# Layer-0 input path rebuilt: on-chip row transposes in place of a second state load, per-layer weight semaphores, PE warm-up matmuls, and an earlier, staggered weight split

A Trainium2 kernel in raw Bass, reviewed for correctness before it was run.

## The reference

~~~python
import numpy as np
import jax
import jax.numpy as jnp
def _softmax(x, axis=-1):
    return jax.nn.softmax(x, axis=axis)
def _gelu(x):
    return jax.nn.gelu(x, approximate=True)
def _silu(x):
    return jax.nn.silu(x)
def _sigmoid(x):
    return jax.nn.sigmoid(x)
def _layernorm(x, axis=-1, eps=1e-05):
    m = jnp.mean(x, axis=axis, keepdims=True)
    v = jnp.var(x, axis=axis, keepdims=True)
    return (x - m) / jnp.sqrt(v + eps)
def _scatter_add(tgt, idx, src, axis=0):
    return tgt.at[idx].add(src)
def _segment_sum(src, seg, n):
    return jax.ops.segment_sum(src, seg, n)
kernel_name = 'mk_rec_standalone_d1_rec_r8_596371'
def setup_inputs(seed: int=0):
    np.random.seed(seed)
    _w = jnp.asarray
    def _rec_inputs():
        import jax
        import jax.numpy as jnp
        _rk = jax.random.key(seed)
        r_state = -0.000928989 + 1.00043 * jax.random.normal(jax.random.fold_in(_rk, 1), (2048, 256), jnp.float32)
        r_token = jax.random.randint(jax.random.fold_in(_rk, 2), (2048,), 49, 31986, jnp.int32)
        return (r_state, r_token)
    r_state, r_token = _rec_inputs()
    def _L0_rec_setup():
        import jax, jax.numpy as jnp
        import numpy as np
        VOCAB = 4000
        HIDDEN = 256
        NLAYERS = 6
        BATCH = 512
        key = jax.random.key(seed)
        k1, k2, k3, k4 = jax.random.split(key, 4)
        state = jax.random.normal(k1, (BATCH, HIDDEN), dtype=jnp.float32)
        token = jax.random.randint(k2, (BATCH,), 0, VOCAB, dtype=jnp.int32)
        ih = jax.random.normal(k3, (NLAYERS, VOCAB, HIDDEN), dtype=jnp.float32) * 0.02
        hh = jax.random.normal(k4, (NLAYERS, HIDDEN, HIDDEN), dtype=jnp.float32) * 0.02
        return {'state': state, 'token': token, 'ih': ih, 'hh': hh}
    _L0_rec_all = _L0_rec_setup()
    _L0_rec_in = {k: v for k, v in _L0_rec_all.items() if k in ('ih', 'hh')}
    del _L0_rec_all
    return {'r_state': r_state, 'r_token': r_token, 'L0_rec_ih': _L0_rec_in['ih'], 'L0_rec_hh': _L0_rec_in['hh']}
def reference(r_state, r_token, L0_rec_ih, L0_rec_hh):
    import jax
    import jax.numpy as jnp
    def _L0_rec_ref(state, token, ih, hh):
        import jax, jax.numpy as jnp
        import numpy as np
        VOCAB = 4000
        HIDDEN = 256
        NLAYERS = 6
        BATCH = 512
        n_layers = ih.shape[0]
        for i in range(n_layers):
            gate = ih[i][token]
            state = jnp.tanh(state + jnp.matmul(state, hh[i]) * gate)
        return state
    y = _L0_rec_ref(r_state, r_token, L0_rec_ih, L0_rec_hh)
    return y
_drawn_inputs = setup_inputs
def setup_inputs(seed=0):
    import zlib
    import numpy as np
    out = dict(_drawn_inputs(seed))
    spreads = {}
    factors = {'L0_rec_ih': 3.854, 'L0_rec_hh': 3.835}
    for name, (base, spread) in spreads.items():
        noise = np.random.default_rng([zlib.crc32(name.encode()), seed]).standard_normal(out[name].shape)
        drawn = base * np.exp(spread * noise) if base else spread * noise
        out[name] = jnp.asarray(drawn.astype(out[name].dtype))
    for name, factor in factors.items():
        out[name] = (out[name] * factor).astype(out[name].dtype)
    return out
~~~

## The kernel before

This version passed the check below.

~~~python
import concourse.bass as bass
from concourse import mybir
from contextlib import ExitStack
def gated_recurrence(nc, state_rows, state_cols, token, gates_first, gates_mid, gates_late, weights, out):
    fp32, fp16 = mybir.dt.float32, mybir.dt.float16
    i32, u32 = mybir.dt.int32, mybir.dt.uint32
    ALU = mybir.AluOpType
    ACT = mybir.ActivationFunctionType
    P = 128
    ROWS, HID = state_rows.shape
    LAYERS = weights.shape[0]
    VOCAB = gates_mid.shape[0]
    TILES = ROWS // P
    PAIR = 2
    PAIRS = TILES // PAIR
    KC = HID // P
    WIDE = PAIR * HID
    CHUNKS = [(0, 1), (1, 3), (3, LAYERS)]
    TABLES = [gates_first, gates_mid, gates_late]
    LAST = LAYERS - 1
    LOOPS = [(1, 3), (3, LAST)]
    LAG = 3
    NMM, NTR, NU = 4, 2, 4
    POOL_ADDS = {3: (0, 1, 2, 3, 4, 5, 6, 7), LAST: (0, 2, 4, 6)}
    SPLIT = LAYERS - 1
    TOP = 14
    STATE_SCALE = float(2 ** 15)
    MANTISSA, BIAS = 23, 127
    def pool_adds(layer):
        for first, chosen in POOL_ADDS.items():
            if layer == first or (first < LAST and first <= layer < LAST):
                return chosen
        return ()
    with ExitStack() as ctx:
        def sb(name, shape, dt):
            return ctx.enter_context(nc.sbuf_tensor(name, shape, dt))
        def sem(name):
            return ctx.enter_context(nc.semaphore(name))
        state = sb("state", [P, TILES, HID], fp32)
        first_cols = sb("first_cols", [P, KC, ROWS], fp32)
        head = sb("head", [P, PAIRS, KC, PAIR * P], fp16)
        rest = sb("rest", [P, PAIRS, KC, PAIR * P], fp16)
        gates = sb("gates", [P, TILES, LAYERS, HID], fp32)
        sums = sb("sums", [P, NU, PAIR, HID], fp32)
        w_full = sb("w_full", [P, LAYERS, KC * HID], fp32)
        w_head = sb("w_head", [P, SPLIT, KC * HID], fp16)
        w_rest = sb("w_rest", [P, SPLIT, KC * HID], fp16)
        w_abs = sb("w_abs", [P, KC * HID], fp32)
        w_sum = sb("w_sum", [P, SPLIT], fp32)
        w_total = sb("w_total", [P, SPLIT], fp32)
        w_expo = sb("w_expo", [P, SPLIT], i32)
        w_up = sb("w_up", [P, SPLIT], i32)
        w_down = sb("w_down", [P, SPLIT], i32)
        ones = sb("ones", [P, P], fp32)
        ident = sb("ident", [P, P], fp32)
        tok = sb("tok", [P, TILES], i32)
        wrap = sb("wrap", [P, TILES], fp32)
        tok_wrapped = sb("tok_wrapped", [P, TILES], fp32)
        index = sb("index", [P, TILES], u32)
        products = [ctx.enter_context(nc.psum_tensor(f"products{i}", [P, PAIR, HID], fp32)) for i in range(NMM)]
        turned = [ctx.enter_context(nc.psum_tensor(f"turned{i}", [P, KC, PAIR * P], fp32)) for i in range(NTR)]
        totals = ctx.enter_context(nc.psum_tensor("totals", [P, SPLIT], fp32))
        tok_in = sem("tok_in")
        w_first_in = sem("w_first_in")
        w_split_in = sem("w_split_in")
        cols_in = [sem(f"cols_in{q}") for q in range(PAIRS)]
        rows_in = [sem(f"rows_in{q}") for q in range(PAIRS)]
        gates_in = [[sem(f"gates{c}_in{q}") for q in range(PAIRS)] for c in range(len(CHUNKS))]
        ident_zero = sem("ident_zero")
        ident_ready = sem("ident_ready")
        ones_ready = sem("ones_ready")
        index_steps = sem("index_steps")
        scale_steps = sem("scale_steps")
        w_sum_ready = sem("w_sum_ready")
        total_ready = sem("total_ready")
        w_head_ready = sem("w_head_ready")
        w_rest_ready = sem("w_rest_ready")
        product_ready = sem("product_ready")
        gated_ready = sem("gated_ready")
        vector_added = sem("vector_added")
        pool_added = sem("pool_added")
        state_ready = sem("state_ready")
        turned_ready = sem("turned_ready")
        head_ready = sem("head_ready")
        rest_ready = sem("rest_ready")
        stored = sem("stored")
        INDEX_STEPS = 3
        SCALE_STEPS = 4
        def pair_rows(t, q):
            return t[:, PAIR * q:PAIR * (q + 1), :]
        block = ctx.enter_context(nc.Block())
        class Layer:
            def __init__(self, at, low):
                self.at, self.low = at, low
            def count(self, per_layer, before):
                return self.at * per_layer + before
            def adds(self, q, pool):
                def made(l, upto=PAIRS):
                    return sum((p in pool_adds(l)) == pool for p in range(upto))
                base = sum(made(l) for l in range(self.low))
                here = made(self.low, q + 1)
                if isinstance(self.at, int):
                    return base + here
                return self.at * made(self.low) + (base - self.low * made(self.low) + here)
        def layers(eng, step):
            step(Layer(0, 0))
            for lo, hi in LOOPS:
                with eng.Fori(lo, hi) as at:
                    step(Layer(at, lo))
            step(Layer(LAST, LAST))
        @block.sync
        def _(sp):
            sp.dma_start(tok[:, :], token.rearrange("(p t) -> p t", t=TILES)).then_inc(tok_in, 16)
            sp.dma_start(w_full[:, 0, :].rearrange("p (c n) -> p c n", c=KC),
                         weights[0].rearrange("(c p) n -> p c n", c=KC)).then_inc(w_first_in, 16)
            rows_v = state_rows.rearrange("(p t) h -> p t h", t=TILES)
            cols_v = state_cols.rearrange("(c k) r -> k c r", c=KC)
            for q in range(PAIRS):
                cols = slice(q * PAIR * P, (q + 1) * PAIR * P)
                sp.dma_start(first_cols[:, :, cols], cols_v[:, :, cols]).then_inc(cols_in[q], 16)
                sp.dma_start(pair_rows(state, q), pair_rows(rows_v, q)).then_inc(rows_in[q], 16)
                if q == 1:
                    for l in range(1, LAYERS):
                        sp.dma_start(w_full[:, l, :].rearrange("p (c n) -> p c n", c=KC),
                                     weights[l].rearrange("(c p) n -> p c n", c=KC)).then_inc(w_split_in, 16)
            out_v = out.rearrange("(p t) h -> p t h", t=TILES)
            for q in range(PAIRS):
                sp.wait_ge(state_ready, LAST * PAIRS + q + 1)
                sp.dma_start(pair_rows(out_v, q), pair_rows(state, q)).then_inc(stored, 16)
            sp.wait_ge(stored, 16 * PAIRS)
        @block.gpsimd
        def _(pool):
            nc.gpsimd.memset(ident[:, :], 0.0).then_inc(ident_zero, 1)
            nc.gpsimd.memset(ones[:, :], 1.0).then_inc(ones_ready, 1)
            pool.wait_ge(ident_zero, 1)
            nc.gpsimd.affine_select(out=ident[:, :], in_=ident[:, :], compare_op=ALU.not_equal, fill=1.0,
                                    base=0, pattern=[[-1, P]], channel_multiplier=1).then_inc(ident_ready, 1)
            pool.wait_ge(index_steps, INDEX_STEPS)
            for c, (lo, hi) in enumerate(CHUNKS):
                for t in range(TILES):
                    pool.indirect_dma_start(
                        gates[:, t, lo:hi, :].rearrange("p l h -> p (l h)"), None, TABLES[c],
                        bass.IndirectOffsetOnAxis(ap=index[:, t:t + 1], axis=0),
                    ).then_inc(gates_in[c][t // PAIR], 16)
            def step(layer):
                for q in pool_adds(layer.low):
                    pool.wait_ge(gated_ready, layer.count(PAIRS, q + 1))
                    nc.gpsimd.tensor_tensor(sums[:, q % NU], sums[:, q % NU], pair_rows(state, q),
                                            ALU.add).then_inc(pool_added, 1)
            for lo, hi in LOOPS:
                if pool_adds(lo):
                    with pool.Fori(lo, hi) as at:
                        step(Layer(at, lo))
            step(Layer(LAST, LAST))
        @block.tensor
        def _(pe):
            def product(layer, q):
                bank = products[q % NMM]
                if layer.low == 0:
                    pe.wait_ge(cols_in[q], 16)
                    if q == 0:
                        pe.wait_ge(w_first_in, 16)
                else:
                    pe.wait_ge(rest_ready, layer.count(PAIRS, q + 1 - PAIRS))
                if layer.low > 0 or q >= NMM:
                    pe.wait_ge(gated_ready, layer.count(PAIRS, q + 1 - NMM))
                for j in range(PAIR):
                    if layer.low == 0:
                        for k in range(KC):
                            cols = (PAIR * q + j) * P
                            last = nc.tensor.matmul(bank[:, j, :], first_cols[:, k, cols:cols + P],
                                                    w_full[:, 0, k * HID:(k + 1) * HID],
                                                    start=(k == 0), stop=(k == KC - 1))
                        continue
                    terms = [(s, w, k) for k in range(KC) for s, w in ((head, w_head), (head, w_rest), (rest, w_head))]
                    for n, (s, w, k) in enumerate(terms):
                        cut = bass.ds((layer.at - 1) * (KC * HID) + k * HID, HID)
                        last = nc.tensor.matmul(bank[:, j, :], s[:, q, k, j * P:(j + 1) * P],
                                                w[:, :, :].rearrange("p l n -> p (l n)")[:, cut],
                                                start=(n == 0), stop=(n == len(terms) - 1))
                last.then_inc(product_ready, 1)
            def turn(layer, q):
                pe.wait_ge(state_ready, layer.count(PAIRS, q + 1))
                if layer.low > 0 or q >= NTR:
                    pe.wait_ge(rest_ready, layer.count(PAIRS, q + 1 - NTR))
                for j in range(PAIR):
                    for k in range(KC):
                        last = nc.tensor.transpose(turned[q % NTR][:, k, j * P:(j + 1) * P],
                                                   state[:, PAIR * q + j, k * P:(k + 1) * P], ident[:, :])
                last.then_inc(turned_ready, 1)
            pe.wait_ge(ident_ready, 1)
            def step(layer):
                for q in range(PAIRS):
                    product(layer, q)
                    if q >= LAG and layer.low < LAST:
                        turn(layer, q - LAG)
                    elif q < LAG and layer.low > 0:
                        turn(Layer(layer.at - 1, max(layer.low - 1, 0)), PAIRS + q - LAG)
                    if layer.low == 0 and q == 5:
                        pe.wait_ge(ones_ready, 1)
                        pe.wait_ge(w_sum_ready, SPLIT)
                        nc.tensor.matmul(totals[:, :], ones[:, :], w_sum[:, :],
                                         start=True, stop=True).then_inc(total_ready, 1)
                if layer.low == 0:
                    pe.wait_ge(w_rest_ready, SPLIT)
            layers(pe, step)
        @block.scalar
        def _(act):
            def make_head(layer, q):
                act.wait_ge(turned_ready, layer.count(PAIRS, q + 1))
                nc.scalar.activation(head[:, q], turned[q % NTR][:, :, :], ACT.Copy,
                                     scale=STATE_SCALE).then_inc(head_ready, 1)
            def new_state(layer, q):
                if q in pool_adds(layer.low):
                    act.wait_ge(pool_added, layer.adds(q, True))
                else:
                    act.wait_ge(vector_added, layer.adds(q, False))
                nc.scalar.activation(pair_rows(state, q), sums[:, q % NU], ACT.Tanh).then_inc(state_ready, 1)
            def step(layer):
                for q in range(PAIRS):
                    if q >= LAG and layer.low < LAST:
                        make_head(layer, q - LAG)
                    elif q < LAG and layer.low > 0:
                        make_head(Layer(layer.at - 1, max(layer.low - 1, 0)), PAIRS + q - LAG)
                    new_state(layer, q)
                    if layer.low == 0 and q < SPLIT:
                        if q == 0:
                            act.wait_ge(w_split_in, 16 * SPLIT)
                        if q >= 1:
                            act.wait_ge(w_sum_ready, q)
                        nc.scalar.activation(w_abs[:, :], w_full[:, 1 + q, :], ACT.Abs,
                                             accum_out=w_sum[:, q:q + 1]).then_inc(w_sum_ready, 1)
                    if layer.low == 0 and q == PAIRS - 1:
                        act.wait_ge(scale_steps, SCALE_STEPS)
                        for l in range(SPLIT):
                            nc.scalar.activation(w_head[:, l, :], w_full[:, 1 + l, :], ACT.Copy,
                                                 scale=w_up[:, l:l + 1].bitcast(fp32)).then_inc(w_head_ready, 1)
            layers(act, step)
        @block.vector
        def _(dve):
            dve.wait_ge(tok_in, 16)
            nc.vector.tensor_scalar(wrap[:, :], tok[:, :], 0.0, float(VOCAB), ALU.is_lt,
                                    ALU.mult).then_inc(index_steps, 1)
            dve.wait_ge(index_steps, 1)
            nc.vector.tensor_tensor(tok_wrapped[:, :], tok[:, :], wrap[:, :], ALU.add).then_inc(index_steps, 1)
            dve.wait_ge(index_steps, 2)
            nc.vector.tensor_scalar(index[:, :], tok_wrapped[:, :], 0.0, float(VOCAB - 1), ALU.max,
                                    ALU.min).then_inc(index_steps, 1)
            def gated(layer, q):
                dve.wait_ge(product_ready, layer.count(PAIRS, q + 1))
                chunk = [c for c, (lo, hi) in enumerate(CHUNKS) if lo <= layer.low < hi][0]
                dve.wait_ge(gates_in[chunk][q], 16 * PAIR)
                if layer.low > 0 or q >= NU:
                    dve.wait_ge(state_ready, layer.count(PAIRS, q + 1 - NU))
                g = gates[:, PAIR * q:PAIR * (q + 1), layer.at, :] if isinstance(layer.at, int) else \
                    gates[:, PAIR * q:PAIR * (q + 1), :, :].rearrange("p t l h -> p t (l h)")[:, :, bass.ds(layer.at * HID, HID)]
                if layer.low == 0:
                    nc.vector.tensor_tensor(sums[:, q % NU], products[q % NMM][:, :, :], g,
                                            ALU.mult).then_inc(gated_ready, 1)
                else:
                    down = w_down[:, :].bitcast(fp32)[:, bass.ds(layer.at - 1, 1)]
                    nc.vector.scalar_tensor_tensor(out=sums[:, q % NU], in0=products[q % NMM][:, :, :], scalar=down,
                                                   in1=g, op0=ALU.mult, op1=ALU.mult).then_inc(gated_ready, 1)
            def add_state(layer, q):
                dve.wait_ge(gated_ready, layer.count(PAIRS, q + 1))
                if layer.low == 0:
                    dve.wait_ge(rows_in[q], 16)
                nc.vector.tensor_tensor(sums[:, q % NU], sums[:, q % NU], pair_rows(state, q),
                                        ALU.add).then_inc(vector_added, 1)
            def make_rest(layer, q):
                dve.wait_ge(head_ready, layer.count(PAIRS, q + 1))
                nc.vector.scalar_tensor_tensor(out=rest[:, q], in0=turned[q % NTR][:, :, :], scalar=STATE_SCALE,
                                               in1=head[:, q], op0=ALU.mult,
                                               op1=ALU.subtract).then_inc(rest_ready, 1)
            REST_LAG = LAG + 1
            def scales():
                dve.wait_ge(total_ready, 1)
                nc.vector.tensor_scalar(w_total[:, :], totals[:, :], 2.0 ** -90, None,
                                        ALU.max).then_inc(scale_steps, 1)
                dve.wait_ge(scale_steps, 1)
                nc.vector.tensor_scalar(w_expo[:, :], w_total[:, :].bitcast(i32), 0x7F800000, None,
                                        ALU.bitwise_and).then_inc(scale_steps, 1)
                dve.wait_ge(scale_steps, 2)
                nc.vector.tensor_scalar(w_up[:, :], w_expo[:, :], -1.0, float((2 * BIAS + TOP) << MANTISSA),
                                        ALU.mult, ALU.add).then_inc(scale_steps, 1)
                nc.vector.tensor_scalar(w_down[:, :], w_expo[:, :], -float((TOP + 15) << MANTISSA), None,
                                        ALU.add).then_inc(scale_steps, 1)
            def step(layer):
                for q in range(PAIRS):
                    gated(layer, q)
                    if q >= REST_LAG and layer.low < LAST:
                        make_rest(layer, q - REST_LAG)
                    elif q < REST_LAG and layer.low > 0:
                        make_rest(Layer(layer.at - 1, max(layer.low - 1, 0)), PAIRS + q - REST_LAG)
                    if q not in pool_adds(layer.low):
                        add_state(layer, q)
                    if layer.low == 0 and q == 6:
                        scales()
                    if layer.low == 0 and q == PAIRS - 1:
                        dve.wait_ge(scale_steps, SCALE_STEPS)
                        for l in range(SPLIT):
                            dve.wait_ge(w_head_ready, l + 1)
                            nc.vector.scalar_tensor_tensor(
                                out=w_rest[:, l, :], in0=w_full[:, 1 + l, :], scalar=w_up[:, l:l + 1].bitcast(fp32),
                                in1=w_head[:, l, :], op0=ALU.mult, op1=ALU.subtract).then_inc(w_rest_ready, 1)
            layers(dve, step)
def kernel(**inputs):
    import numpy as _np
    import concourse.bacc as _bacc
    from concourse import mybir as _mybir
    from concourse.bass_utils import run_bass_kernel_spmd as _run
    state = _np.asarray(inputs["r_state"])
    token = _np.asarray(inputs["r_token"])
    ih = _np.asarray(inputs["L0_rec_ih"])
    hh = _np.asarray(inputs["L0_rec_hh"])
    rows, hid = state.shape
    layers, vocab, _ = ih.shape
    def together(lo, hi):
        return ih[lo:hi].transpose(1, 0, 2).reshape(vocab, (hi - lo) * hid)
    host = {
        "state_rows": state,
        "state_cols": state.reshape(128, rows // 128, hid).transpose(2, 1, 0).reshape(hid, rows),
        "token": token,
        "gates_first": together(0, 1),
        "gates_mid": together(1, 3),
        "gates_late": together(3, layers),
        "weights": hh,
    }
    nc = _bacc.Bacc("TRN2", target_bir_lowering=False, num_devices=1)
    arrays, args = {}, []
    for name, a in host.items():
        a = _np.ascontiguousarray(a)
        arrays[f"in_{name}"] = a
        args.append(nc.dram_tensor(f"in_{name}", a.shape, _mybir.dt.from_np(a.dtype), kind="ExternalInput").ap())
    args.append(nc.dram_tensor("out_0", (rows, hid), _mybir.dt.float32, kind="ExternalOutput").ap())
    gated_recurrence(nc, *args)
    r = _run(nc, [arrays], core_ids=[0])
    return r.results[0]["out_0"]
~~~

## The change

The kernel stops loading the state twice. The row layout that layer 0's addition needs is now produced on the PE by transposing the already loaded `first_cols` into a new PSUM bank, `first_rows`, which VectorE adds directly. The weight DMAs are spread between the column loads with one semaphore each. The fp16 split of the weights starts at pair 6, and the PE waits per layer for just the weights it is about to use. Nine matmuls of `ones` by `ones` keep the PE busy while the first data arrive.

~~~diff
--- before.py
+++ after.py
@@ -1,14 +1,14 @@
 import concourse.bass as bass
 from concourse import mybir
 from contextlib import ExitStack
-def gated_recurrence(nc, state_rows, state_cols, token, gates_first, gates_mid, gates_late, weights, out):
+def gated_recurrence(nc, state_cols, token, gates_first, gates_mid, gates_late, weights, out):
     fp32, fp16 = mybir.dt.float32, mybir.dt.float16
     i32, u32 = mybir.dt.int32, mybir.dt.uint32
     ALU = mybir.AluOpType
     ACT = mybir.ActivationFunctionType
     P = 128
-    ROWS, HID = state_rows.shape
+    HID, ROWS = state_cols.shape
     LAYERS = weights.shape[0]
     VOCAB = gates_mid.shape[0]
     TILES = ROWS // P
     PAIR = 2
@@ -21,8 +21,11 @@
     LOOPS = [(1, 3), (3, LAST)]
     LAG = 3
     NMM, NTR, NU = 4, 2, 4
     POOL_ADDS = {3: (0, 1, 2, 3, 4, 5, 6, 7), LAST: (0, 2, 4, 6)}
+    WARM = 9
+    TOTAL_AT = 5
+    SPLIT_AT = {6: (0, 1, 2), 7: (3, 4)}
     SPLIT = LAYERS - 1
     TOP = 14
     STATE_SCALE = float(2 ** 15)
     MANTISSA, BIAS = 23, 127
@@ -58,14 +61,15 @@
         tok_wrapped = sb("tok_wrapped", [P, TILES], fp32)
         index = sb("index", [P, TILES], u32)
         products = [ctx.enter_context(nc.psum_tensor(f"products{i}", [P, PAIR, HID], fp32)) for i in range(NMM)]
         turned = [ctx.enter_context(nc.psum_tensor(f"turned{i}", [P, KC, PAIR * P], fp32)) for i in range(NTR)]
-        totals = ctx.enter_context(nc.psum_tensor("totals", [P, SPLIT], fp32))
+        first_rows = ctx.enter_context(nc.psum_tensor("first_rows", [P, PAIR, HID], fp32))
+        totals = ctx.enter_context(nc.psum_tensor("totals", [P, P], fp32))
         tok_in = sem("tok_in")
         w_first_in = sem("w_first_in")
-        w_split_in = sem("w_split_in")
+        w_split_in = [sem(f"w_split_in{l}") for l in range(SPLIT)]
         cols_in = [sem(f"cols_in{q}") for q in range(PAIRS)]
-        rows_in = [sem(f"rows_in{q}") for q in range(PAIRS)]
+        rows_ready = sem("rows_ready")
         gates_in = [[sem(f"gates{c}_in{q}") for q in range(PAIRS)] for c in range(len(CHUNKS))]
         ident_zero = sem("ident_zero")
         ident_ready = sem("ident_ready")
         ones_ready = sem("ones_ready")
@@ -110,29 +114,27 @@
             step(Layer(LAST, LAST))
         @block.sync
         def _(sp):
             sp.dma_start(tok[:, :], token.rearrange("(p t) -> p t", t=TILES)).then_inc(tok_in, 16)
-            sp.dma_start(w_full[:, 0, :].rearrange("p (c n) -> p c n", c=KC),
-                         weights[0].rearrange("(c p) n -> p c n", c=KC)).then_inc(w_first_in, 16)
-            rows_v = state_rows.rearrange("(p t) h -> p t h", t=TILES)
             cols_v = state_cols.rearrange("(c k) r -> k c r", c=KC)
             for q in range(PAIRS):
                 cols = slice(q * PAIR * P, (q + 1) * PAIR * P)
                 sp.dma_start(first_cols[:, :, cols], cols_v[:, :, cols]).then_inc(cols_in[q], 16)
-                sp.dma_start(pair_rows(state, q), pair_rows(rows_v, q)).then_inc(rows_in[q], 16)
-                if q == 1:
-                    for l in range(1, LAYERS):
-                        sp.dma_start(w_full[:, l, :].rearrange("p (c n) -> p c n", c=KC),
-                                     weights[l].rearrange("(c p) n -> p c n", c=KC)).then_inc(w_split_in, 16)
+                if q == 0:
+                    sp.dma_start(w_full[:, 0, :].rearrange("p (c n) -> p c n", c=KC),
+                                 weights[0].rearrange("(c p) n -> p c n", c=KC)).then_inc(w_first_in, 16)
+                elif q < LAYERS:
+                    sp.dma_start(w_full[:, q, :].rearrange("p (c n) -> p c n", c=KC),
+                                 weights[q].rearrange("(c p) n -> p c n", c=KC)).then_inc(w_split_in[q - 1], 16)
             out_v = out.rearrange("(p t) h -> p t h", t=TILES)
             for q in range(PAIRS):
                 sp.wait_ge(state_ready, LAST * PAIRS + q + 1)
                 sp.dma_start(pair_rows(out_v, q), pair_rows(state, q)).then_inc(stored, 16)
             sp.wait_ge(stored, 16 * PAIRS)
         @block.gpsimd
         def _(pool):
+            nc.gpsimd.memset(ones[:, :], 1.0).then_inc(ones_ready, 1)
             nc.gpsimd.memset(ident[:, :], 0.0).then_inc(ident_zero, 1)
-            nc.gpsimd.memset(ones[:, :], 1.0).then_inc(ones_ready, 1)
             pool.wait_ge(ident_zero, 1)
             nc.gpsimd.affine_select(out=ident[:, :], in_=ident[:, :], compare_op=ALU.not_equal, fill=1.0,
                                     base=0, pattern=[[-1, P]], channel_multiplier=1).then_inc(ident_ready, 1)
             pool.wait_ge(index_steps, INDEX_STEPS)
@@ -161,8 +163,10 @@
                     if q == 0:
                         pe.wait_ge(w_first_in, 16)
                 else:
                     pe.wait_ge(rest_ready, layer.count(PAIRS, q + 1 - PAIRS))
+                if layer.low > 0 and q == 0:
+                    pe.wait_ge(w_rest_ready, layer.count(1, 0))
                 if layer.low > 0 or q >= NMM:
                     pe.wait_ge(gated_ready, layer.count(PAIRS, q + 1 - NMM))
                 for j in range(PAIR):
                     if layer.low == 0:
@@ -187,23 +191,34 @@
                     for k in range(KC):
                         last = nc.tensor.transpose(turned[q % NTR][:, k, j * P:(j + 1) * P],
                                                    state[:, PAIR * q + j, k * P:(k + 1) * P], ident[:, :])
                 last.then_inc(turned_ready, 1)
+            def turn_first(q):
+                if q >= 1:
+                    pe.wait_ge(vector_added, q)
+                for j in range(PAIR):
+                    for k in range(KC):
+                        cols = (PAIR * q + j) * P
+                        last = nc.tensor.transpose(first_rows[:, j, k * P:(k + 1) * P],
+                                                   first_cols[:, k, cols:cols + P], ident[:, :])
+                last.then_inc(rows_ready, 1)
+            pe.wait_ge(ones_ready, 1)
+            for _ in range(WARM):
+                nc.tensor.matmul(totals[:, :], ones[:, :], ones[:, :], start=True, stop=True)
             pe.wait_ge(ident_ready, 1)
             def step(layer):
                 for q in range(PAIRS):
                     product(layer, q)
+                    if layer.low == 0:
+                        turn_first(q)
                     if q >= LAG and layer.low < LAST:
                         turn(layer, q - LAG)
                     elif q < LAG and layer.low > 0:
                         turn(Layer(layer.at - 1, max(layer.low - 1, 0)), PAIRS + q - LAG)
-                    if layer.low == 0 and q == 5:
-                        pe.wait_ge(ones_ready, 1)
+                    if layer.low == 0 and q == TOTAL_AT:
                         pe.wait_ge(w_sum_ready, SPLIT)
-                        nc.tensor.matmul(totals[:, :], ones[:, :], w_sum[:, :],
+                        nc.tensor.matmul(totals[:, :SPLIT], ones[:, :], w_sum[:, :],
                                          start=True, stop=True).then_inc(total_ready, 1)
-                if layer.low == 0:
-                    pe.wait_ge(w_rest_ready, SPLIT)
             layers(pe, step)
         @block.scalar
         def _(act):
             def make_head(layer, q):
@@ -223,17 +238,16 @@
                     elif q < LAG and layer.low > 0:
                         make_head(Layer(layer.at - 1, max(layer.low - 1, 0)), PAIRS + q - LAG)
                     new_state(layer, q)
                     if layer.low == 0 and q < SPLIT:
-                        if q == 0:
-                            act.wait_ge(w_split_in, 16 * SPLIT)
+                        act.wait_ge(w_split_in[q], 16)
                         if q >= 1:
                             act.wait_ge(w_sum_ready, q)
                         nc.scalar.activation(w_abs[:, :], w_full[:, 1 + q, :], ACT.Abs,
                                              accum_out=w_sum[:, q:q + 1]).then_inc(w_sum_ready, 1)
-                    if layer.low == 0 and q == PAIRS - 1:
+                    if layer.low == 0 and q > TOTAL_AT:
                         act.wait_ge(scale_steps, SCALE_STEPS)
-                        for l in range(SPLIT):
+                        for l in SPLIT_AT[q]:
                             nc.scalar.activation(w_head[:, l, :], w_full[:, 1 + l, :], ACT.Copy,
                                                  scale=w_up[:, l:l + 1].bitcast(fp32)).then_inc(w_head_ready, 1)
             layers(act, step)
         @block.vector
@@ -263,20 +277,20 @@
                                                    in1=g, op0=ALU.mult, op1=ALU.mult).then_inc(gated_ready, 1)
             def add_state(layer, q):
                 dve.wait_ge(gated_ready, layer.count(PAIRS, q + 1))
                 if layer.low == 0:
-                    dve.wait_ge(rows_in[q], 16)
-                nc.vector.tensor_tensor(sums[:, q % NU], sums[:, q % NU], pair_rows(state, q),
-                                        ALU.add).then_inc(vector_added, 1)
+                    dve.wait_ge(rows_ready, q + 1)
+                old = first_rows[:, :, :] if layer.low == 0 else pair_rows(state, q)
+                nc.vector.tensor_tensor(sums[:, q % NU], sums[:, q % NU], old, ALU.add).then_inc(vector_added, 1)
             def make_rest(layer, q):
                 dve.wait_ge(head_ready, layer.count(PAIRS, q + 1))
                 nc.vector.scalar_tensor_tensor(out=rest[:, q], in0=turned[q % NTR][:, :, :], scalar=STATE_SCALE,
                                                in1=head[:, q], op0=ALU.mult,
                                                op1=ALU.subtract).then_inc(rest_ready, 1)
             REST_LAG = LAG + 1
             def scales():
                 dve.wait_ge(total_ready, 1)
-                nc.vector.tensor_scalar(w_total[:, :], totals[:, :], 2.0 ** -90, None,
+                nc.vector.tensor_scalar(w_total[:, :], totals[:, :SPLIT], 2.0 ** -90, None,
                                         ALU.max).then_inc(scale_steps, 1)
                 dve.wait_ge(scale_steps, 1)
                 nc.vector.tensor_scalar(w_expo[:, :], w_total[:, :].bitcast(i32), 0x7F800000, None,
                                         ALU.bitwise_and).then_inc(scale_steps, 1)
@@ -293,13 +307,13 @@
                     elif q < REST_LAG and layer.low > 0:
                         make_rest(Layer(layer.at - 1, max(layer.low - 1, 0)), PAIRS + q - REST_LAG)
                     if q not in pool_adds(layer.low):
                         add_state(layer, q)
-                    if layer.low == 0 and q == 6:
+                    if layer.low == 0 and q == TOTAL_AT:
                         scales()
-                    if layer.low == 0 and q == PAIRS - 1:
+                    if layer.low == 0 and q > TOTAL_AT:
                         dve.wait_ge(scale_steps, SCALE_STEPS)
-                        for l in range(SPLIT):
+                        for l in SPLIT_AT[q]:
                             dve.wait_ge(w_head_ready, l + 1)
                             nc.vector.scalar_tensor_tensor(
                                 out=w_rest[:, l, :], in0=w_full[:, 1 + l, :], scalar=w_up[:, l:l + 1].bitcast(fp32),
                                 in1=w_head[:, l, :], op0=ALU.mult, op1=ALU.subtract).then_inc(w_rest_ready, 1)
@@ -317,9 +331,8 @@
     layers, vocab, _ = ih.shape
     def together(lo, hi):
         return ih[lo:hi].transpose(1, 0, 2).reshape(vocab, (hi - lo) * hid)
     host = {
-        "state_rows": state,
         "state_cols": state.reshape(128, rows // 128, hid).transpose(2, 1, 0).reshape(hid, rows),
         "token": token,
         "gates_first": together(0, 1),
         "gates_mid": together(1, 3),
~~~

## The check

The check is the build for the chip, then a run in the instruction-level simulator with its race detector on. The run must end, and the outputs must be finite and agree with the reference within bounds. The ways it can end:

A. it passes
B. a data race: two accesses to the same memory (SBUF, PSUM or DRAM) that nothing orders, a PSUM bank conflict among them
C. a semaphore race: a wait that different increments can meet, or an increment or clear that is not ordered with a wait and can change what the wait sees
D. deadlock or hang: instructions wait on each other for ever, whether the build finds the cycle, the simulator stops, or the run times out
E. NaN or inf turns up in an output or on the way
F. wrong values: finite, but they differ from the reference by more than the check allows
G. a read of memory that was never written or still holds another tile's data, or an access out of bounds
H. the build refuses the kernel: no space, an operand or instruction that the hardware rules do not allow, or a check of the builder such as low-precision accumulation
I. the chip stops the program with an error

## The review, before the run

**`first_rows` (new, one buffer).** PE writes it in `turn_first(q)` and DVE reads it in layer 0's `add_state`.
- Read after write: `last.then_inc(rows_ready, 1)` against `dve.wait_ge(rows_ready, q + 1)`, one increment per pair.
- Write after read: `if q >= 1: pe.wait_ge(vector_added, q)`. In layer 0 `pool_adds(0)` is empty, so `vector_added` is q exactly when pair q-1 has been added.
- PE and DVE therefore alternate on this bank, with no overlap.

**Layout.** Column `t*128+p` of `state_cols` is row `p*T+t`. The transpose of `first_cols[:, k, cols:cols+P]` with t = 2q+j gives partition p, hidden k*128 onward. That matches the old "(p t) h" load and the output view. The add takes one PSUM input and one SBUF input, which the PSUM page in the Trainium skill allows.

**PSUM space.** `products` takes 4 banks, `turned` 2 and `first_rows` 1, each exactly 2 KiB. `totals` is 512 bytes in the eighth bank. It fits, and no two tensors share a bank.

**`totals`.** Nine warm matmuls write it with no wait between them, and the final one writes it after them. All are PE writes with `start=True`, and PE matmuls complete in order; the unchanged accumulation chains rely on the same rule. DVE reads only after `total_ready`, and nothing writes afterwards. `ones` is covered by `pe.wait_ge(ones_ready, 1)`.

**`state` without a load.** Layer 0 no longer reads it. Tanh writes each pair before `turn` reads it, through `state_ready`. GpSimd adds only from layer 3. No unwritten read remains.

**Weights.** The loop loads `w_full[:, 1..5]` at q = 1..5, each on `w_split_in[q - 1]`; ACT waits for the matching one before Abs. DVE's later read of `w_full` is ordered through ACT and `w_head_ready`. `SPLIT_AT` covers l = 0..4 once, in order, on both engines.

**Relaxed PE wait.** `pe.wait_ge(w_rest_ready, layer.count(1, 0))` asks for a count of `at`. Layer `at` reads split index at-1, whose DVE increment is number `at`. `w_head` is ordered too, because DVE waits for `w_head_ready >= l + 1` first. Loops 1..2 and 3..4 and layer 5 each wait for their own count.

**Deadlock, layer 0.**
- q=3: `turn(0,0)` needs `state_ready` 1, and `turn_first(3)` needs `vector_added` 3. Both come from earlier pairs.
- q=5: PE's `turn(0,2)` needs `rest_ready` 1, made by DVE at q=4. The totals matmul needs five `w_sum_ready`, the last from ACT at q=4. That follows `new_state(0,4)`, which needs only `add_state(0,4)`.
- DVE enters `scales()` after `add_state(0,5)`, whose `rows_ready` 6 PE posts before the totals matmul. No cycle.
- q=6: DVE waits for `w_head_ready` 1..3. ACT needs `vector_added` 7, posted just before, and `turned_ready` 4. The latter needs `rest_ready` 2 from DVE at q=5.
- q=7: `turn_first(7)` needs `vector_added` 7, and `turn(0,4)` needs `rest_ready` 3 from DVE at q=6. The last two splits follow `add_state(0,7)`.
- Layer 1, pair 0: PE needs `rest_ready` 1, `w_rest_ready` 1 and `gated_ready` 5, all available.

**Other checks.**
- `w_down` is covered by DVE's own `scale_steps` wait at q=6, before its first use in layer 1.
- `ident` is waited for before any transpose.
- Host dictionary order matches the new signature, and `HID, ROWS` is unpacked in the new order.
- Each new semaphore has a single producer, so no wait can be met by a different increment.
- The weight split arithmetic is unchanged. The fp32 transpose is the one already used for `turned`.

**Least trusted.** The unsynchronised rewriting of `totals` by the warm matmuls comes first, if the race detector treated PE writes without accumulation differently. The `at * 1 + 0` wait expression comes next; it has the same form as the existing register waits.

Chances: A 91%, B 3%, C 1%, D 2%, E 0.5%, F 1%, G 0.5%, H 1%, I 0%.

Forecast: A.

## The result

The version passed the check.

## Which parts matter

Each of these was run through the same check:

- the change without its part at lines 191 to 205 (from `pe.wait_ge(ident_ready, 1)`) of the kernel before: was refused by the build ("AssertionError: matmul output free dimension mismatch: expected 5 (rhs free dimension), but got 128 /   line 157, in gated_recurrence: @block.tensor /   line 210, in _: layers(pe, step)")

## Why

The run settles that the whole version builds, finishes, raises no race and agrees with the reference. The reasons below are read from the code.

**One `first_rows` bank for eight pairs.** PE writes it in `turn_first`, and VectorE reads it in layer 0's `add_state`. `last.then_inc(rows_ready, 1)` against `dve.wait_ge(rows_ready, q + 1)` orders each read after its write. `pe.wait_ge(vector_added, q)` orders each rewrite after the previous read. `pool_adds(0)` is empty, so VectorE makes every layer-0 addition and `vector_added` reaches q exactly when pairs 0 to q-1 are added.

Without that wait, PE at pair 1 would have nothing else to hold it back from overwriting pair 0's rows: a race (not run). A second full buffer does not fit beside the present tensors. Eight 2 KiB tensors plus the 512 bytes of `totals` are 16,896 bytes, above the 16,384 of a PSUM partition. The present set fills seven banks and part of the eighth.

**`totals` is now 128 columns wide.** The warm matmuls need the width, so the sum matmul and `scales()` must slice `totals[:, :SPLIT]`. The run without the part at lines 191 to 205 decides this for the sum matmul (the slice in `scales()` was not tried): the build stopped with "matmul output free dimension mismatch: expected 5 (rhs free dimension), but got 128". The ten writes come from one engine with `start=True`, and VectorE reads only after `total_ready`.

**Where the sum sits.** The totals matmul waits for `w_sum_ready` 5, whose last increment ScalarE makes at layer 0, q = 4. Before that, ScalarE needs `turned_ready` 2, from PE's `turn(0,1)` at q = 4, and `vector_added` 5, which needs `turn_first(4)`. Both precede the matmul at `TOTAL_AT = 5` in PE's order.

With `TOTAL_AT = 3` alone, `SPLIT_AT[4]` would raise a KeyError while the kernel is traced, since `SPLIT_AT` has entries for 6 and 7 alone (not run). With empty entries added for q = 4 and 5, PE would stop at q = 3, before its own `turn(0,1)`. ScalarE would wait at q = 4 for that transpose and never make the fifth sum: a deadlock (not run). VectorE's `scales()` comes after `add_state(0,5)`, and `rows_ready` 6 precedes the totals matmul on PE, so that side has no cycle either.

**Split at q = 6 and 7.** `SPLIT_AT` names 0 to 4 once each, in ascending order. ScalarE and VectorE walk the same lists, so `w_head_ready >= l + 1` and the order of `w_rest_ready` both hold.

**Per-layer weight wait.** `pe.wait_ge(w_rest_ready, layer.count(1, 0))` asks for `at`. Layer `at` reads split `at - 1`, which is increment number `at`. An offset of -1 would let PE read a split before VectorE wrote it (not run). `w_head` is covered because VectorE waits for it before making `w_rest`.

**Weight loads.** Each of the five loads has its own semaphore, and `elif q < LAYERS` reaches q = 1 to 5. Staged waits of 16, 32 and so on against one shared semaphore would be unsafe. The DMA page of the Trainium skill states that increments of a later transfer can fill an earlier one's count.

**State without a load.** Tanh writes each pair of `state` before `turn` reads it through `state_ready`. The column order `t * 128 + p` in `state_cols` makes the transpose give the same rows as the old "(p t) h" load.

The evidence does not isolate any ordering wait. The one partial version stopped at the build, so it shows a shape coupling and nothing about races or hangs. No timing is shown for the warm-up or for the removed load.

## On a chip

Nothing shown is a chip run, so the gain from the nine warm matmuls and from dropping the row load is open. The Trainium skill's ScalarE page describes Tanh as a table approximation built to an error budget. By the code, `first_rows` and `totals` lie in banks of their own with semaphores between PE and VectorE, so no new bank collision is expected.

## The review in hindsight

The forecast was right. The deciding steps were the two-way count on `first_rows`, with `rows_ready` one way and `vector_added` the other, and the layer-0 walk that placed the waits it lists against the other engines' order at q = 3, 5, 6 and 7. At q = 5 the walk left out `turned_ready` 2, which ScalarE's `make_head(0,1)` needs before the fifth sum; PE's `turn(0,1)` at q = 4 supplies it, so the conclusion stands. Reading `layer.count(1, 0)` as "a count of `at`" against split `at - 1` closed the relaxed wait.

The least trusted place, the unsynchronised rewriting of `totals` by the warm matmuls, was closed in the same review by PE order and `start=True`, and the run raised nothing there.

The review checked the size of `totals` and its writes, but did not name the slice `totals[:, :SPLIT]` that the widening made necessary. The partial run shows that the build refuses the kernel without the slice on the matmul. The new version has it in both places, so the omission did not affect the forecast.

## What to carry to other kernels

When a load is replaced by an on-chip product in a single buffer, look for both orders: a count that releases the reader and one that releases the next write. When a scratch tensor is widened for a second use, find every older use of its full slice; here the build refused a matmul whose output had grown from 5 to 128 columns. When a wait moves earlier in one engine's loop, list what the other engines need from that engine before they can satisfy it. Give each DMA in flight its own semaphore if it is waited for separately.
